# A change to a kernel

A Trainium2 kernel in Tile. Each change is traced through the code before it is run; then its result is given, and at the end why.

## The inputs

From the reference program:

~~~python
kernel_name = 'mk_sandwich_d1_jaxref_r4_7a4c79'
_drawn_inputs = setup_inputs
def setup_inputs(seed: int=0):
    np.random.seed(seed)
    _w = jnp.asarray
    def _L0_attn_setup():
        import jax, jax.numpy as jnp
        import numpy as np
        B, N, D = (8, 256, 256)
        H = 16
        HD = D // H
        key = jax.random.key(seed)
        ks = jax.random.split(key, 5)
        s = 0.02
        return {'x': jax.random.normal(ks[0], (B, N, D), dtype=jnp.float32), 'w_attn': jax.random.normal(ks[1], (D, 3 * D), dtype=jnp.float32) * s, 'b_attn': jnp.zeros((3 * D,), dtype=jnp.float32), 'w_proj': jax.random.normal(ks[2], (D, D), dtype=jnp.float32) * s, 'b_proj': jnp.zeros((D,), dtype=jnp.float32)}
    _L0_attn_in = _L0_attn_setup()
    def _L0_ffn_setup():
        import jax, jax.numpy as jnp
        import numpy as np
        D_IN, D_HID = (256, 1024)
        def _ternary(key, shape):
            return jax.random.randint(key, shape, -1, 2).astype(jnp.float32)
        def _tlin(x, w, s):
            return jnp.einsum('bsi,oi->bso', x, w) * s
        key = jax.random.key(seed)
        ks = jax.random.split(key, 12)
        inv = lambda fan: 1.0 / np.sqrt(fan).astype(np.float32)
        return {'x': jax.random.normal(ks[0], (4, 512, D_IN), dtype=jnp.float32), 'w1_w': _ternary(ks[1], (D_HID, D_IN)), 'w1_s': jax.random.uniform(ks[2], (D_HID,), dtype=jnp.float32) * inv(D_IN), 'w2_w': _ternary(ks[3], (D_HID, D_IN)), 'w2_s': jax.random.uniform(ks[4], (D_HID,), dtype=jnp.float32) * inv(D_IN), 'h1_w': _ternary(ks[5], (D_HID, D_HID)), 'h1_s': jax.random.uniform(ks[6], (D_HID,), dtype=jnp.float32) * inv(D_HID), 'h2_w': _ternary(ks[7], (D_HID, D_HID)), 'h2_s': jax.random.uniform(ks[8], (D_HID,), dtype=jnp.float32) * inv(D_HID), 'w3_w': _ternary(ks[9], (D_IN, D_HID)), 'w3_s': jax.random.uniform(ks[10], (D_IN,), dtype=jnp.float32) * inv(D_HID)}
    _L0_ffn_in = _L0_ffn_setup()
    _d = {'L0_attn_x': _L0_attn_in['x'], 'L0_attn_w_attn': _L0_attn_in['w_attn'], 'L0_attn_b_attn': _L0_attn_in['b_attn'], 'L0_attn_w_proj': _L0_attn_in['w_proj'], 'L0_attn_b_proj': _L0_attn_in['b_proj'], 'L0_ffn_w1_w': _L0_ffn_in['w1_w'], 'L0_ffn_w1_s': _L0_ffn_in['w1_s'], 'L0_ffn_w2_w': _L0_ffn_in['w2_w'], 'L0_ffn_w2_s': _L0_ffn_in['w2_s'], 'L0_ffn_h1_w': _L0_ffn_in['h1_w'], 'L0_ffn_h1_s': _L0_ffn_in['h1_s'], 'L0_ffn_h2_w': _L0_ffn_in['h2_w'], 'L0_ffn_h2_s': _L0_ffn_in['h2_s'], 'L0_ffn_w3_w': _L0_ffn_in['w3_w'], 'L0_ffn_w3_s': _L0_ffn_in['w3_s']}
    _x0 = _d['L0_attn_x']
    _d['L0_attn_x'] = jax.random.normal(jax.random.fold_in(jax.random.key(seed), 1), (1, 4096, 256), dtype=_x0.dtype)
    del _x0
    return _d
def setup_inputs(seed=0):
    import zlib
    import numpy as np
    out = dict(_drawn_inputs(seed))
    spreads = {'L0_attn_b_attn': (0.0, 0.1), 'L0_attn_b_proj': (0.0, 0.1)}
    factors = {}
    for name, (base, spread) in spreads.items():
        noise = np.random.default_rng([zlib.crc32(name.encode()), seed]).standard_normal(out[name].shape)
        drawn = base * np.exp(spread * noise) if base else spread * noise
        out[name] = jnp.asarray(drawn.astype(out[name].dtype))
    for name, factor in factors.items():
        out[name] = (out[name] * factor).astype(out[name].dtype)
    return out
~~~

## The kernel

This version passes the check below. Parts that the changes do not touch are left out, as marked.

~~~python
from collections import deque
from contextlib import ExitStack
import concourse.bass as bass
import concourse.tile as tile
from concourse import mybir
from concourse._compat import with_exitstack
from concourse.masks import make_identity
F32 = mybir.dt.float32
F32R = mybir.dt.float32r
AF = mybir.ActivationFunctionType
ALU = mybir.AluOpType
AX = mybir.AxisListType
PSUM = bass.MemoryType.PSUM
P = 128
QB = 512
NT = QB // P
# ... lines 17 to 20 left out
class Background:
    def __init__(self):
        self.work = deque()
    def add(self, name, gen, size, first=False):
        self.work.insert(0 if first else len(self.work), [name, gen, size])
    def step(self):
        while self.work:
            head = self.work[0]
            head[2] = max(head[2] - 1, 0)
            if next(head[1], False) is not False:
                return
            self.work.popleft()
    def pace(self, left):
        for _ in range(-(-sum(size for *_, size in self.work) // left)):
            self.step()
    def finish(self, name=None):
        while self.work and (name is None or any(w[0] == name for w in self.work)):
            self.step()
@with_exitstack
def sandwich_kernel(
# ... lines 41 to 55 left out
    w3: bass.AP,
    w3_s: bass.AP,
    out: bass.AP,
):
    nc = tc.nc
    S, D = x.shape
    F = w1.shape[1]
    H = 16
    HD = D // H
    HW = 32
    VW = HD + 1
    G = H // 4
    NB = S // QB
    DC = D // P
# ... lines 70 to 76 stand in the diff
    stat = ctx.enter_context(tc.tile_pool(name="stat", bufs=3))
    def rows(src, j):
        return src[j * QB : (j + 1) * QB, :].rearrange("(t p) d -> p t d", p=P)
    def load_block(j, src=x):
        t = xpool.tile([P, NT, D], F32, tag="x", name=f"x{j}")
        nc.sync.dma_start(out=t, in_=rows(src, j))
        return t
    x1 = [
        scratch.tile([QB, D], F32, tag=f"x1_{j}", name=f"x1_{j}") for j in range(NB)
    ]
    xb = {j: load_block(j) for j in range(2)}
    flag = ctx.enter_context(tc.tile_pool(name="flag", bufs=1)).tile(
        [1, 1], mybir.dt.int32, tag="flag", name="flag"
    )
    sources = {"w1": w1, "w2": w2, "h1": h1, "h2": h2, "w3": w3}
    rounded = {
        key: scratch.tile(list(src.shape), F32, tag=f"r_{key}", name=f"r_{key}")
        for key, src in sources.items()
    }
    ident = const.tile([P, P], F32, tag="ident", name="ident")
    make_identity(nc, ident)
    neghalf = const.tile([P, NT], F32, tag="neghalf", name="neghalf")
    nc.gpsimd.memset(neghalf, -0.5)
    def layernorm_stats(src, mv, t):
        st = stat.tile([P, nc.vector.BN_STATS_DIM], F32, tag="bn", name="bn")
        nc.vector.bn_stats(st, src)
        nc.vector.bn_aggr(mv[:, t, :], st)
    def layernorm_rstd(mv):
        ve = stat.tile([P, NT], F32, tag="ve", name="ve")
        nc.vector.tensor_scalar_add(ve, mv[:, :, 1], EPS)
        rstd = stat.tile([P, NT], F32, tag="rstd", name="rstd")
        nc.gpsimd.tensor_tensor(rstd, ve, neghalf, ALU.pow)
        return rstd
    def normalize(dst, src, mv, rstd, t, engine=nc.vector):
# ... lines 111 to 123 stand in the diff
        def bank(name):
# ... lines 125 to 134 stand in the diff
        )
        bv = aw.tile([P, DC], F32, tag="bv", name="bv")
        nc.scalar.dma_start(out=bv, in_=b_attn[2 * D : 3 * D].rearrange("(c p) -> p c", p=P))
        bqk = aw.tile([P, 2 * DC], F32, tag="bqk", name="bqk")
        nc.scalar.dma_start(out=bqk, in_=b_attn[0 : 2 * D].rearrange("(s p) -> p s", p=P))
        nc.vector.tensor_scalar(bqk[:, 0:DC], bqk[:, 0:DC], SCALE, None, ALU.mult)
        two = aw.tile([P, 1], F32, tag="two", name="two")
        nc.vector.tensor_reduce(
            two,
            ident.rearrange("p (h e) -> p h e", e=HW)[:, :, 0:2],
            AX.XY,
            ALU.add,
        )
        identr = aw.tile([P, P], F32R, tag="identr", name="identr")
# ... lines 149 to 157 stand in the diff
        nc.gpsimd.affine_select(
            out=mask[:, QB - P : QB],
            in_=mask[:, QB - P : QB],
            compare_op=ALU.is_ge,
            fill=NEG,
            base=0,
# ... lines 164 to 166 left out
        kT, vb, qT, mT = [], [], {}, {}
        halves_of = {
            (s, j): scratch.tile([H, 2, HD, QB], F32, tag=f"{s}_{j}", name=f"{s}_{j}")
            for s in ("k", "qh", "ql")
            for j in range(NB)
        }
        def features(j, s, c, engine):
            i = "qk".index(s)
            ps = two_banks(f"p{s}_{j}_{c}")[:, 0, :]
# ... lines 176 to 187 stand in the diff
                AF.Identity,
# ... lines 189 to 214 stand in the diff
        def prep(j, engine=nc.gpsimd):
            xj = xb[j] if j in xb else load_block(j)
            for _ in range(3):
                yield True
            mv = stat.tile([P, NT, 2], F32, tag="mv", name=f"mv_{j}")
# ... lines 220 to 226 stand in the diff
            nc.gpsimd.memset(v_j[:, :, H * VW :], 0.0)
            v_heads = v_j[:, :, 0 : H * VW].rearrange("p t (h e) -> p t h e", e=VW)
            nc.gpsimd.memset(v_heads[:, :, :, HD:VW], 1.0)
# ... lines 230 to 236 stand in the diff
            for c in range(DC):
                for t in range(NT):
                    nc.tensor.transpose(
                        ps[:, c, t * P : (t + 1) * P], xj[:, t, c * P : (c + 1) * P], ident
                    )
            nc.scalar.copy(xT, ps)
            yield True
            for s in "kq":
                for c in range(DC):
                    features(j, s, c, engine)
                    yield True
            for half in range(0, NT, 2):
                ps = two_banks(f"pv_{j}_{half}")[:, 0, :].rearrange("p (t f) -> p t f", t=2)
                for t in range(2):
                    for c in range(DC):
                        nc.tensor.matmul(
                            ps[:, t, :],
                            lhsT=xT[:, c, (half + t) * P : (half + t + 1) * P],
                            rhs=wv[:, c, :],
                            start=(c == 0),
                            stop=(c == DC - 1),
                        )
                nc.scalar.copy(
                    v_heads[:, half : half + 2, :, 0:HD],
                    ps.rearrange("p t (h d) -> p t h d", d=HD),
# ... lines 262 to 268 stand in the diff
            neg = stat.tile([P, NT, 4], F32, tag="neg", name=f"neg_{j}_{g}")
            for t in range(NT):
                mx = stat.tile([P, 4, NB], F32, tag="mx", name=f"mx_{j}_{g}_{t}")
                for c in range(j + 1):
                    n = QB if c < j else (t + 1) * P
                    yield [(j, g, t, c, pr, n, mx, neg, mcol) for pr in (1, 0)]
        class MaxUnit:
            passes = 2
            def __init__(self, j, g, t, c, pr, n, mx, neg, mcol):
                self.at = j, g, t, c, pr
                self.n, self.mx, self.neg, self.mcol = n, mx, neg, mcol
                self.ps = {h: bank(f"pm_{j}_{g}_{t}_{c}_{h}") for h in (2 * pr, 2 * pr + 1)}
                self.diagonal = c == j
            def one_pass(self, m):
                j, g, t, c, pr = self.at
                n = self.n
                for h, ps in self.ps.items():
                    r = slice(h * HW, (h + 1) * HW)
# ... lines 287 to 293 stand in the diff
            def finish(self):
                j, g, t, c, pr = self.at
                n = self.n
                for h, ps in self.ps.items():
                    if not self.diagonal:
                        nc.vector.tensor_reduce(
                            self.mx[:, h, c : c + 1], ps[:, 0:n], AX.X, ALU.max
                        )
                        continue
                    nc.vector.tensor_tensor_reduce(
                        out=ps[:, 0:n],
                        in0=ps[:, 0:n],
                        in1=mask[:, QB - n : QB],
                        scale=1.0,
                        scalar=-3.0e38,
                        op0=ALU.add,
                        op1=ALU.max,
                        accum_out=self.mx[:, h, c : c + 1],
                    )
                if not (self.diagonal and pr == 0):
                    return False
                neg, mcol = self.neg, self.mcol
                nc.vector.tensor_reduce(
                    neg[:, t, :], self.mx[:, :, 0 : j + 1], AX.X, ALU.max, negate=True
                )
                if t < NT - 1:
                    return False
                high = stat.tile([P, NT, 4], F32R, tag="high", name=f"high_{j}_{g}")
                nc.vector.tensor_copy(high, neg)
                nc.vector.tensor_copy(mcol[:, :, 0:P:HW], high)
                nc.vector.tensor_tensor(mcol[:, :, 1:P:HW], neg, high, ALU.subtract)
                return True
            def to_rows(self):
                j, g = self.at[:2]
                ps = two_banks(f"pmt_{j}_{g}")[:, 0, :]
                for t in range(NT):
                    nc.tensor.matmul(
                        ps[:, t * P : (t + 1) * P],
# ... lines 332 to 336 left out
                mrow = wk2.tile([P, QB], F32R, tag="mrow", name=f"mrow_{j}_{g}")
                nc.vector.tensor_copy(mrow, ps)
                mT[j, g] = mrow
        class ScoreUnit:
            passes = 3
# ... lines 342 to 348 stand in the diff
            def one_pass(self, m):
                j, g, kt, pr = self.at
                a = ones if m == 2 else self.k
                b = mT[j, g] if m == 2 else qT[j, g][m]
                for i in range(2):
                    r = slice((2 * pr + i) * HW, (2 * pr + i + 1) * HW)
                    nc.tensor.matmul(
                        self.ps[:, i, self.q0 :],
# ... lines 357 to 361 left out
            def finish(self):
                j, g, kt, pr = self.at
                q0 = self.q0
                e = ep.tile([P, 2, QB], F32, tag="e", name=f"e_{j}_{g}_{kt}_{pr}")
                nc.scalar.activation(e[:, :, q0:], self.ps[:, :, q0:], AF.Exp)
                if self.diagonal:
                    at = e[:, :, q0 : q0 + P]
                    nc.gpsimd.affine_select(
                        out=at,
                        in_=at,
                        compare_op=ALU.is_ge,
                        fill=0.0,
                        base=0,
                        pattern=[[0, 2], [1, P]],
                        channel_multiplier=-1,
                    )
                return e
        class Values:
# ... lines 380 to 382 left out
            def add(self, j, g, kt, q0, es, now):
                mid = (q0 + QB) // 2
                for half in ((q0, mid), (mid, QB)):
                    self.queue.append((now + LAG, j, g, kt, half, es))
            def step(self, now):
                if not self.queue or self.queue[0][0] > now:
                    return
                _, j, g, kt, (lo, hi), es = self.queue.popleft()
                last = NT * (j + 1) - 1
                if self.av is None:
                    self.av = ps_av.tile([P, QB], F32, tag="av", name=f"av_{j}_{g}")
                for h in range(4):
                    o = (4 * g + h) * VW
                    nc.tensor.matmul(
                        self.av[h * HW : (h + 1) * HW, lo:hi],
                        lhsT=vb[kt // NT][:, kt % NT, o : o + HW],
                        rhs=es[h // 2][:, h % 2, lo:hi],
                        start=(kt == 0 and lo == 0),
                        stop=(kt == last and hi == QB),
                    )
                if kt == last and hi == QB:
                    av_sb = wk1.tile([P, QB], F32, tag="av_sb", name=f"av_sb_{j}_{g}")
# ... lines 405 to 475 stand in the diff
        PW = 256
        fit = aw.tile([P, PW], F32, tag="fit", name="fit")
        nc.gpsimd.memset(fit, 1.0)
        def halve_weights():
            places = [
                (key, (slice(c * P, (c + 1) * P), slice(o, o + PW)))
                for key, src in sources.items()
                for c in range(src.shape[0] // P)
                for o in range(0, src.shape[1], PW)
            ]
            loaded, done = deque(), deque()
            def load(key, at):
                w = wk2.tile([P, PW], F32, tag="wc", name="wc")
                nc.sync.dma_start(out=w, in_=sources[key][at])
                loaded.append(w)
            def store():
                key, at, hi = done.popleft()
# ... lines 493 to 495 left out
            for n, (key, at) in enumerate(places):
# ... lines 497 to 501 left out
                hi = wk2.tile([P, PW], F32R, tag="wh", name="wh")
                nc.gpsimd.tensor_copy(hi, w)
                nc.gpsimd.tensor_tensor(w, w, hi, ALU.subtract)
                nc.gpsimd.tensor_scalar(w, w, 0.0, None, ALU.is_equal)
                nc.gpsimd.tensor_tensor(fit, fit, w, ALU.mult)
                done.append((key, at, hi))
                yield True
            store()
        def count_low():
            col = stat.tile([P, 1], F32, tag="col", name="col")
            nc.vector.tensor_reduce(col, fit, AX.X, ALU.add)
            ps = two_banks("pcol")[:, 0, :]
            nc.tensor.transpose(ps[0:1, 0:P], col, ident)
            total = stat.tile([1, 1], F32, tag="total", name="total")
            nc.vector.tensor_reduce(total, ps[0:1, 0:P], AX.X, ALU.add)
# ... lines 517 to 533 stand in the diff
        stream = (pair for item in items for pair in maxima(*item))
        rows_due = deque()
        def issue(*units):
            for m in range(3):
                for unit in units:
# ... lines 539 to 541 left out
            for unit in units:
                done = unit.finish()
                if unit.passes == 3:
                    left.append(done)
                elif done:
                    rows_due.append((now + 4, unit))
            return left
        def rows_of(limit):
# ... lines 550 to 555 stand in the diff
            nc.tensor.matmul(
                ps,
                lhsT=bv[:, c : c + 1].to_broadcast([P, P]),
                rhs=wp[:, c, :],
                start=(c == 0),
                stop=(c == DC - 1),
            )
        nc.vector.tensor_tensor(bp, bp, ps, ALU.add)
        for j in range(2):
            for _ in prep(j, (nc.vector, nc.gpsimd)[j]):
                pass
            if j == 0:
                for n in range(2):
                    queries(*items[n])
        while issued < first[1] + LEAD:
            for args in next(stream):
                issue(MaxUnit(*args))
            issued += 1
        rows_of(now + 4)
        for n, (j, g) in enumerate(items):
            if n + 2 < len(items):
# ... lines 577 to 582 stand in the diff
                if (g, kt) == (0, 2) and j + 2 < NB:
                    bg.add(("prep", j + 2), prep(j + 2), PREP)
                due = begun + (goal - begun) * (kt + 1) // count[n] - issued
                pairs = [next(stream) for _ in range(due)]
                issued += due
                es = []
                if pairs:
                    for pr in range(2):
                        score = ScoreUnit(j, g, kt, pr)
                        es += issue(score, MaxUnit(*pairs[0][pr]))
                        values.step(now + pr)
# ... lines 594 to 596 left out
                else:
                    es = issue(ScoreUnit(j, g, kt, 0), ScoreUnit(j, g, kt, 1))
                    values.step(now)
                    values.step(now + 1)
                now += 2
                values.add(j, g, kt, max(kt - NT * j, 0) * P, es, now - 1)
                rows_of(now)
                bg.pace(count[n] - kt + count[n] * max(G - 2 - g, 0))
                if j > 0 and kt % 4 == 2 and kt < NT * j:
# ... lines 606 to 613 stand in the diff
            now += 1
        bg.finish()
    def load_scale(pool, src, tag):
        s = pool.tile([P, FC], F32, tag=tag, name=tag)
        nc.gpsimd.dma_start(out=s, in_=src.rearrange("(c p) -> p c", p=P))
        return s
    fs = ctx.enter_context(tc.tile_pool(name="fs", bufs=1))
    s1 = load_scale(fs, w1_s, "s1")
    s2 = load_scale(fs, w2_s, "s2")
    sh1 = load_scale(fs, h1_s, "sh1")
    sh2 = load_scale(fs, h2_s, "sh2")
# ... lines 625 to 712 stand in the diff
                    nc.vector.scalar_tensor_tensor(
# ... lines 714 to 731 stand in the diff
                    for c in range(FC):
# ... lines 733 to 740 stand in the diff
                    nc.vector.tensor_tensor(y[:, t, :], ps[:, 0:D], s3, ALU.mult)
                    layernorm_stats(y[:, t, :], mv, t)
                rstd = layernorm_rstd(mv)
                for t in range(NT):
                    normalize(y[:, t, :], y[:, t, :], mv, rstd, t)
                    nc.gpsimd.tensor_tensor(y[:, t, :], y[:, t, :], xb[j][:, t, :], ALU.add)
# ... lines 747 to 775 left out
        nc.dram_tensor(k, v.shape, mybir.dt.from_np(v.dtype), kind="ExternalInput").ap()
# ... lines 777 to 783 left out
~~~

## The check

Each version is built for the chip and then run in the instruction-level simulator with its race detector on. The run must end, and the outputs must be finite and agree with the reference within bounds. A version can fail by a data race, a semaphore race, a deadlock, NaN or inf, wrong values, a read of memory that it has not written, or a refusal by the build. The simulator fills memory that was never written with NaN and refuses most reads of bytes that still belong to an earlier tile. Tile gives a tile its slot at its first write; tiles of one tag take their slots in the order in which the code first writes them, while other ready work may be reordered; a deadlock over slots is found when the kernel is built. The race detector takes semaphore waits and drains, with what follows from them, as order. Queue order serves between TensorE's matmuls and transposes, except in the row-tile case below; on another engine it does not order a compute instruction's write after an earlier compute instruction's read, whatever the distance. It also counts as data races, when nothing orders them, two engines on one PSUM bank and 32-partition quadrant, reads included; two matmuls from different row tiles of one tiling mode into one bank and quadrant; and two Pool instructions in which different Q7 cores both read or both write the same 16 partitions, the cores being counted from each operand's start partition. A wait on an engine's compute instruction covers its earlier compute instructions. Most reads of SBUF or PSUM bytes last written under another tensor's name are refused, padding included.

## Change 1, to the kernel above

~~~diff
--- before.py
+++ after.py
@@ -70,7 +70,7 @@
     FC = F // P
     SCALE = HD ** -0.5
     const = ctx.enter_context(tc.tile_pool(name="const", bufs=1))
-    xpool = ctx.enter_context(tc.tile_pool(name="xpool", bufs=2))
+    xpool = ctx.enter_context(tc.tile_pool(name="xpool", bufs=3))
     scratch = ctx.enter_context(
         tc.tile_pool(name="scratch", bufs=1, space=bass.MemoryType.DRAM)
     )
@@ -111,13 +111,117 @@
         engine.tensor_scalar(
             dst, src, mv[:, t, 0:1], rstd[:, t : t + 1], ALU.subtract, ALU.mult
         )
+    pieces = ctx.enter_context(tc.tile_pool(name="pieces", bufs=1))
+    def piece(tag, name, dtype=F32):
+        return pieces.tile([P, QB], dtype, tag=tag, name=name)
+    def weight_pieces(key, tags):
+        return {
+            (c, o): piece(tag, f"{key}_{c}_{o}", F32R) for (c, o), tag in tags.items()
+        }
+    spare = [f"{t}{i}" for t in ("wqk", "full", "hi", "lo") for i in range(2)]
+    TAGS = {key: {(c, o): spare.pop(0) for c in range(DC) for o in range(2)} for key in ("w1", "w2")}
+    for key, g in (("h1", 0), ("h2", 2)):
+        TAGS[key] = {(c, o): f"k{c}_{g + o}" for o in range(2) for c in range(FC)}
+    def load_pieces(src, tiles):
+        for (c, o), t in tiles.items():
+            nc.sync.dma_start(
+                out=t.bitcast(F32), in_=src[c * P : (c + 1) * P, o * QB : (o + 1) * QB]
+            )
+    wp = const.tile([P, DC, D], F32, tag="wp", name="wp")
+    bp = const.tile([P, D], F32, tag="bp", name="bp")
+    weighed = [scratch.tile([G, P, QB], F32, tag=f"av_{j}", name=f"avd_{j}") for j in range(NB)]
+    inverse = [scratch.tile([H, QB], F32, tag=f"inv_{j}", name=f"invd_{j}") for j in range(NB)]
+    PREP, PROJECT, NORM = 22, 20, 12
+    def project(j, room):
+        xj = load_block(j)
+        sums = stat.tile([P, H * QB // P], F32, tag="sums", name=f"sums_{j}")
+        heads = weighed[j].rearrange("g (h e) n -> (g h) e n", e=HW)
+        nc.sync.dma_start(out=sums, in_=heads[:, HD, :].rearrange("h (a n) -> h a n", a=8))
+        for _ in range(3):
+            yield True
+        nc.vector.reciprocal(sums, sums)
+        yield True
+        nc.sync.dma_start(out=inverse[j].rearrange("h (a n) -> (h a) n", a=8), in_=sums)
+        oT, inv = room.features(j)
+        for c in range(DC):
+            mine = slice(8 * c, 8 * (c + 1))
+            nc.sync.dma_start(out=oT[:, c, :], in_=heads[mine, 0:HD, :])
+            nc.sync.dma_start(
+                out=inv[:, c, :],
+                in_=inverse[j][mine, None, :].to_broadcast([8, HD, QB]),
+            )
+        for _ in range(4):
+            yield True
+        for c in range(DC):
+            nc.gpsimd.tensor_tensor(oT[:, c, :], oT[:, c, :], inv[:, c, :], ALU.mult)
+            yield True
+        for _ in range(2):
+            yield True
+        y = room.tokens(j)
+        mv = stat.tile([P, NT, 2], F32, tag="mv", name=f"mvy_{j}")
+        for half in range(0, NT, 2):
+            ps = room.bank(f"py_{j}_{half}").rearrange("p (t f) -> p t f", t=2)
+            for t in range(2):
+                for c in range(DC):
+                    nc.tensor.matmul(
+                        ps[:, t, :],
+                        lhsT=oT[:, c, (half + t) * P : (half + t + 1) * P],
+                        rhs=wp[:, c, :],
+                        start=(c == 0),
+                        stop=(c == DC - 1),
+                    )
+            nc.vector.tensor_tensor(
+                y[:, half : half + 2, :],
+                ps,
+                bp[:, None, :].to_broadcast([P, 2, D]),
+                ALU.add,
+            )
+            for t in range(2):
+                layernorm_stats(y[:, half + t, :], mv, half + t)
+            yield True
+        rstd = layernorm_rstd(mv)
+        for t in range(NT):
+            normalize(y[:, t, :], y[:, t, :], mv, rstd, t, nc.gpsimd)
+            nc.gpsimd.tensor_tensor(y[:, t, :], y[:, t, :], xj[:, t, :], ALU.add)
+            yield True
+        nc.sync.dma_start(out=rows(x1[j], 0), in_=y)
+        yield True
+    def norm_block(j, room, done):
+        xj = xb[j] = load_block(0, x1[j])
+        for _ in range(3):
+            yield True
+        mv = stat.tile([P, NT, 2], F32, tag="mv", name=f"mvf_{j}")
+        for t in range(NT):
+            layernorm_stats(xj[:, t, :], mv, t)
+            yield True
+        rstd = layernorm_rstd(mv)
+        xh = room.tokens(j)
+        for t in range(NT):
+            normalize(xh[:, t, :], xj[:, t, :], mv, rstd, t)
+        yield True
+        pts = [room.bank(f"ptf_{j}_{c}") for c in range(DC)]
+        for c in range(DC):
+            for t in range(NT):
+                nc.tensor.transpose(
+                    pts[c][:, t * P : (t + 1) * P], xh[:, t, c * P : (c + 1) * P], ident
+                )
+        done(pts)
+        yield True
+    ALL_ENGINES = {
+        mybir.EngineType.PE,
+        mybir.EngineType.Pool,
+        mybir.EngineType.DVE,
+        mybir.EngineType.Activation,
+        mybir.EngineType.SP,
+    }
+    xT0 = const.tile([P, DC, QB], F32, tag="xT0", name="xT0")
     with ExitStack() as actx:
         aw = actx.enter_context(tc.tile_pool(name="aw", bufs=1))
         kv = actx.enter_context(tc.tile_pool(name="kv", bufs=1))
         wk2 = actx.enter_context(tc.tile_pool(name="wk2", bufs=2))
         wk1 = actx.enter_context(tc.tile_pool(name="wk1", bufs=1))
         qp = actx.enter_context(tc.tile_pool(name="qp", bufs=3))
-        ep = actx.enter_context(tc.tile_pool(name="ep", bufs=6))
+        ep = actx.enter_context(tc.tile_pool(name="ep", bufs=5))
         ps_s = actx.enter_context(tc.tile_pool(name="ps_s", bufs=2, space=PSUM))
         ps_av = actx.enter_context(tc.tile_pool(name="ps_av", bufs=1, space=PSUM))
         ps_m = actx.enter_context(tc.tile_pool(name="ps_m", bufs=3, space=PSUM))
@@ -125,10 +229,16 @@
             return ps_m.tile([P, 512], F32, tag="m", name=name)
         def two_banks(name):
             return ps_s.tile([P, 2, QB], F32, tag="s", name=name)
-        wqk = aw.tile([P, DC, 2 * D], F32, tag="wqk", name="wqk")
-        nc.scalar.dma_start(
-            out=wqk, in_=w_attn[:, 0 : 2 * D].rearrange("(c p) f -> p c f", p=P)
-        )
+        class Room:
+            def bank(self, name):
+                return two_banks(name)[:, 0, :]
+            def features(self, j):
+                return [wk1.tile([P, DC, QB], F32, tag=t, name=f"{t}_{j}") for t in ("o", "inv")]
+            def tokens(self, j):
+                return wk1.tile([P, NT, D], F32, tag="y", name=f"y_{j}")
+        wqk = [piece(f"wqk{d}", f"wqk{d}") for d in range(DC)]
+        for d in range(DC):
+            nc.scalar.dma_start(out=wqk[d], in_=w_attn[d * P : (d + 1) * P, 0 : 2 * D])
         wv = aw.tile([P, DC, D], F32, tag="wv", name="wv")
         nc.scalar.dma_start(
             out=wv, in_=w_attn[:, 2 * D : 3 * D].rearrange("(c p) f -> p c f", p=P)
@@ -149,9 +259,7 @@
         nc.vector.tensor_copy(identr, ident)
         ones = aw.tile([P, P], F32R, tag="ones", name="ones")
         nc.vector.tensor_copy(ones, two.to_broadcast([P, P]))
-        wp = aw.tile([P, DC, D], F32, tag="wp", name="wp")
         nc.scalar.dma_start(out=wp, in_=w_proj.rearrange("(c p) f -> p c f", p=P))
-        bp = aw.tile([P, D], F32, tag="bp", name="bp")
         nc.scalar.dma_start(out=bp, in_=b_proj.partition_broadcast(P))
         mask = aw.tile([P, QB], F32, tag="mask", name="mask")
         nc.gpsimd.memset(mask, 0.0)
@@ -176,12 +284,12 @@
             for d in range(DC):
                 nc.tensor.matmul(
                     ps,
-                    lhsT=wqk[:, d, i * D + c * P : i * D + (c + 1) * P],
+                    lhsT=wqk[d][:, i * D + c * P : i * D + (c + 1) * P],
                     rhs=xTs[j][:, d, :],
                     start=(d == 0),
                     stop=(d == DC - 1),
                 )
-            full = wk2.tile([P, QB], F32, tag="full", name=f"full{s}_{j}_{c}")
+            full = piece(f"full{c % 2}", f"full{s}_{j}_{c}")
             nc.scalar.activation(
                 full,
                 ps,
@@ -189,26 +297,26 @@
                 bias=bqk[:, i * DC + c : i * DC + c + 1],
                 scale=1.0 if i else SCALE,
             )
-            hi = wk2.tile([P, QB], F32R, tag="hi", name=f"hi{s}_{j}_{c}")
-            engine.tensor_copy(hi, full)
-            lo = wk2.tile([P, QB], F32R, tag="lo", name=f"lo{s}_{j}_{c}")
-            engine.tensor_tensor(lo, full, hi, ALU.subtract)
+            hi = piece(f"hi{c % 2}", f"hi{s}_{j}_{c}")
+            engine.tensor_copy(hi.bitcast(F32R), full)
+            lo = piece(f"lo{c % 2}", f"lo{s}_{j}_{c}")
+            engine.tensor_tensor(lo.bitcast(F32R), full, hi.bitcast(F32R), ALU.subtract)
             for half, part in enumerate((hi, lo)):
                 places = [("k", half)] if i else [(("qh", "ql")[half], d) for d in range(2)]
                 for key, d in places:
                     nc.sync.dma_start(
-                        out=halves_of[key, j][8 * c : 8 * (c + 1), d], in_=part.bitcast(F32)
+                        out=halves_of[key, j][8 * c : 8 * (c + 1), d], in_=part
                     )
         def load_rows(dst, key, j, g):
             nc.sync.dma_start(
-                out=dst.bitcast(F32),
+                out=dst,
                 in_=halves_of[key, j][4 * g : 4 * (g + 1)].rearrange("h s d n -> (h s d) n"),
             )
         def queries(j, g):
             parts = []
             for tag in ("qh", "ql"):
                 q = qp.tile([P, QB], F32R, tag=tag, name=f"{tag}_{j}_{g}")
-                load_rows(q, tag, j, g)
+                load_rows(q.bitcast(F32), tag, j, g)
                 parts.append(q)
             qT[j, g] = parts
         xTs = {}
@@ -220,7 +328,7 @@
             for t in range(NT):
                 layernorm_stats(xj[:, t, :], mv, t)
                 yield True
-            k_j = kv.tile([P, G, QB], F32R, tag=f"k{j}", name=f"k{j}")
+            k_j = [piece(f"k{j}_{g}", f"k{j}_{g}", F32R) for g in range(G)]
             kT.append(k_j)
             v_j = kv.tile([P, NT, H * VW + HD], F32, tag=f"v{j}", name=f"v{j}")
             vb.append(v_j)
@@ -230,7 +338,8 @@
             rstd = layernorm_rstd(mv)
             for t in range(NT):
                 normalize(xj[:, t, :], xj[:, t, :], mv, rstd, t, engine)
-            for _ in range(4):
+                yield True
+            for _ in range(3):
                 yield True
             xT = xTs[j] = wk1.tile([P, DC, QB], F32, tag="T", name=f"xT_{j}")
             ps = two_banks(f"pt_{j}")
@@ -262,7 +371,7 @@
                 )
                 if half == 0:
                     for g in range(G):
-                        load_rows(k_j[:, g, :], "k", j, g)
+                        load_rows(k_j[g].bitcast(F32), "k", j, g)
                 yield True
         def maxima(j, g):
             mcol = mcols[g % 2]
@@ -287,7 +396,7 @@
                     nc.tensor.matmul(
                         ps[:, 0:n],
                         lhsT=qT[j, g][m][r, t * P : (t + 1) * P],
-                        rhs=kT[c][r, g, 0:n],
+                        rhs=kT[c][g][r, 0:n],
                         start=(m == 0),
                         stop=(m == 1),
                     )
@@ -342,7 +451,7 @@
             def __init__(self, j, g, kt, pr):
                 self.at = j, g, kt, pr
                 c, tt = divmod(kt, NT)
-                self.k = kT[c][:, g, tt * P : (tt + 1) * P]
+                self.k = kT[c][g][:, tt * P : (tt + 1) * P]
                 self.diagonal = c == j
                 self.q0 = tt * P if self.diagonal else 0
                 self.ps = ps_s.tile([P, 2, QB], F32, tag="s", name=f"s_{j}_{g}_{kt}_{pr}")
@@ -405,71 +514,8 @@
                     nc.scalar.copy(av_sb, self.av)
                     self.av = None
                     nc.sync.dma_start(out=weighed[j][g], in_=av_sb)
-                    if g == G - 1:
-                        bg.add(("project", j), project(j), PROJECT)
-        weighed = [
-            scratch.tile([G, P, QB], F32, tag=f"av_{j}", name=f"avd_{j}") for j in range(NB)
-        ]
-        inverse = [
-            scratch.tile([H, QB], F32, tag=f"inv_{j}", name=f"invd_{j}") for j in range(NB)
-        ]
-        PREP, PROJECT = 19, 16
-        def project(j):
-            xj = load_block(j)
-            sums = stat.tile([P, H * QB // P], F32, tag="sums", name=f"sums_{j}")
-            heads = weighed[j].rearrange("g (h e) n -> (g h) e n", e=HW)
-            nc.sync.dma_start(
-                out=sums, in_=heads[:, HD, :].rearrange("h (a n) -> h a n", a=8)
-            )
-            for _ in range(3):
-                yield True
-            nc.vector.reciprocal(sums, sums)
-            yield True
-            nc.sync.dma_start(out=inverse[j].rearrange("h (a n) -> (h a) n", a=8), in_=sums)
-            oT = wk1.tile([P, DC, QB], F32, tag="o", name=f"oT_{j}")
-            inv = wk1.tile([P, DC, QB], F32, tag="inv", name=f"inv_{j}")
-            for c in range(DC):
-                mine = slice(8 * c, 8 * (c + 1))
-                nc.sync.dma_start(out=oT[:, c, :], in_=heads[mine, 0:HD, :])
-                nc.sync.dma_start(
-                    out=inv[:, c, :],
-                    in_=inverse[j][mine, None, :].to_broadcast([8, HD, QB]),
-                )
-            for _ in range(4):
-                yield True
-            for c in range(DC):
-                nc.gpsimd.tensor_tensor(oT[:, c, :], oT[:, c, :], inv[:, c, :], ALU.mult)
-                yield True
-            for _ in range(2):
-                yield True
-            y = wk1.tile([P, NT, D], F32, tag="y", name=f"y_{j}")
-            mv = stat.tile([P, NT, 2], F32, tag="mv", name=f"mvy_{j}")
-            for half in range(0, NT, 2):
-                ps = two_banks(f"py_{j}_{half}")[:, 0, :].rearrange("p (t f) -> p t f", t=2)
-                for t in range(2):
-                    for c in range(DC):
-                        nc.tensor.matmul(
-                            ps[:, t, :],
-                            lhsT=oT[:, c, (half + t) * P : (half + t + 1) * P],
-                            rhs=wp[:, c, :],
-                            start=(c == 0),
-                            stop=(c == DC - 1),
-                        )
-                nc.vector.tensor_tensor(
-                    y[:, half : half + 2, :],
-                    ps,
-                    bp[:, None, :].to_broadcast([P, 2, D]),
-                    ALU.add,
-                )
-                for t in range(2):
-                    layernorm_stats(y[:, half + t, :], mv, half + t)
-                yield True
-            rstd = layernorm_rstd(mv)
-            for t in range(NT):
-                normalize(y[:, t, :], y[:, t, :], mv, rstd, t, nc.gpsimd)
-                nc.gpsimd.tensor_tensor(y[:, t, :], y[:, t, :], xj[:, t, :], ALU.add)
-            nc.sync.dma_start(out=rows(x1[j], 0), in_=y)
-            yield True
+                    if g == G - 1 and j < NB - 1:
+                        bg.add(("project", j), project(j, room), PROJECT)
         mcols = [aw.tile([P, NT, P], F32R, tag=f"mcol{i}", name=f"mcol{i}") for i in range(2)]
         for mcol in mcols:
             nc.gpsimd.memset(mcol.bitcast(F32), 0.0)
@@ -517,17 +563,11 @@
             nc.vector.tensor_scalar(flag, total, float(P * PW), None, ALU.is_lt)
         bg = Background()
         halving = halve_weights()
-        actx.enter_context(
-            tc.manual_schedule(
-                engines={
-                    mybir.EngineType.PE,
-                    mybir.EngineType.Pool,
-                    mybir.EngineType.DVE,
-                    mybir.EngineType.Activation,
-                    mybir.EngineType.SP,
-                }
-            )
-        )
+        actx.enter_context(tc.manual_schedule(engines=ALL_ENGINES))
+        room = Room()
+        def first_features(pts):
+            for c in range(DC):
+                nc.scalar.copy(xT0[:, c, :], pts[c])
         items = [(j, g) for j in range(NB) for g in range(G)]
         count = [NT * (j + 1) for j, g in items]
         first = [sum(count[:n]) for n in range(len(items) + 1)]
@@ -550,6 +590,7 @@
             while rows_due and rows_due[0][0] <= limit:
                 rows_due.popleft()[1].to_rows()
         values = Values()
+        W = {}
         issued = now = 0
         ps = two_banks("pb")[:, 0, 0:D]
         for c in range(DC):
@@ -577,6 +618,21 @@
                 queries(*items[n + 2])
             if g == G - 1 and j + 2 < NB:
                 bg.finish(("prep", j + 2))
+            if (j, g) == (NB - 2, 0):
+                for key in ("w1", "w2"):
+                    W[key] = weight_pieces(key, TAGS[key])
+                    load_pieces(rounded[key], W[key])
+            if (j, g) == (NB - 1, G - 2):
+                for _ in halving:
+                    pass
+                W["h1"] = weight_pieces("h1", TAGS["h1"])
+                load_pieces(rounded["h1"], W["h1"])
+                bg.add(("norm", 0), norm_block(0, room, first_features), NORM)
+            if (j, g) == (NB - 1, G - 1):
+                W["h2"] = weight_pieces(
+                    "h2", {a: t for a, t in TAGS["h2"].items() if a[1] == 0}
+                )
+                load_pieces(rounded["h2"], W["h2"])
             begun = issued
             goal = min(first[min(n + 2, len(items))] + LEAD, first[-1])
             for kt in range(count[n]):
@@ -606,8 +662,6 @@
                     next(halving, None)
             rows_of(now + 2)
             if n == len(items) - 2:
-                for _ in halving:
-                    pass
                 count_low()
         while values.queue:
             values.step(now)
@@ -625,88 +679,93 @@
     s3 = fs.tile([P, D], F32, tag="s3", name="s3")
     nc.gpsimd.dma_start(out=s3, in_=w3_s.partition_broadcast(P))
     def feed_forward(halves):
-        DT = F32R if halves else F32
         parts = 2 if halves else 1
         with ExitStack() as fctx:
             fw = fctx.enter_context(tc.tile_pool(name="fw", bufs=1))
+            f1 = fctx.enter_context(tc.tile_pool(name="f1", bufs=1))
             f2 = fctx.enter_context(tc.tile_pool(name="f2", bufs=2))
             hp = fctx.enter_context(tc.tile_pool(name="hp", bufs=2 if halves else 3))
             ps_f = fctx.enter_context(tc.tile_pool(name="ps_f", bufs=6, space=PSUM))
             ps_t = fctx.enter_context(tc.tile_pool(name="ps_t", bufs=2, space=PSUM))
-            def load_weights(key, eng, pieces=1):
-                src = rounded[key] if halves else sources[key]
-                k, n = src.shape[0] // P, src.shape[1]
-                w = fw.tile([P, k, n], DT, tag=key, name=f"{key}_{parts}")
-                raw = w.bitcast(F32) if halves else w
-                view = src.rearrange("(c p) f -> p c f", p=P)
-                step = n // pieces
-                for i in range(pieces):
-                    s = slice(i * step, (i + 1) * step)
-                    eng.dma_start(out=raw[:, :, s], in_=view[:, :, s])
-                return w
-            w1_sb = load_weights("w1", nc.sync, 2)
-            w2_sb = load_weights("w2", nc.scalar, 2)
-            h1_sb = load_weights("h1", nc.sync, 4)
-            h2_sb = load_weights("h2", nc.scalar, 4)
-            w3_sb = load_weights("w3", nc.sync)
+            fctx.enter_context(tc.manual_schedule(engines=ALL_ENGINES))
+            def single(ap):
+                return ap.bitcast(F32R) if halves else ap
+            class Room:
+                def bank(self, name):
+                    return ps_t.tile([P, QB], F32, tag="t", name=f"{name}_{parts}")
+                def features(self, j):
+                    return [
+                        t for i in range(parts, 3) for t in activations(DC, f"oi{i}_{parts}")
+                    ]
+                def tokens(self, j):
+                    return f1.tile([P, NT, D], F32, tag="y", name=f"yn_{j}_{parts}")
+            w3_r = fw.tile([P, FC, D], F32R, tag="w3", name=f"w3_{parts}")
+            w3_sb = w3_r.bitcast(F32)
+            if halves:
+                last = weight_pieces("h2", {a: t for a, t in TAGS["h2"].items() if a[1] == 1})
+                load_pieces(rounded["h2"], last)
+                tiles = {**W, "h2": {**W["h2"], **last}}
+            nc.sync.dma_start(
+                out=w3_sb, in_=(rounded if halves else sources)["w3"].rearrange("(c p) f -> p c f", p=P)
+            )
+            def weights(key, oc, kc):
+                if halves:
+                    at = slice(oc % 4 * P, (oc % 4 + 1) * P)
+                    return [tiles[key][c, oc // 4][:, at] for c in range(kc)]
+                w = f2.tile([P, FC, P], F32, tag="raw", name=f"{key}_{oc}")
+                src = sources[key][:, oc * P : (oc + 1) * P]
+                nc.sync.dma_start(out=w[:, 0:kc, :], in_=src.rearrange("(c p) f -> p c f", p=P))
+                return [w[:, c, :] for c in range(kc)]
             def activations(n, name):
-                if not halves:
-                    return (hp.tile([P, n, QB], F32, tag=f"h{n}", name=name),)
-                return tuple(
-                    hp.tile([P, n, QB], F32R, tag=f"h{n}{p}", name=f"{name}{p}") for p in "hl"
-                )
+                return [
+                    hp.tile([P, n, QB], F32, tag=f"h{n}{p}", name=f"{name}{p}")
+                    for p in "hl"[:parts]
+                ]
             def settle(dst, c, full):
                 if halves:
-                    hi, lo = dst
-                    nc.vector.tensor_copy(hi[:, c, :], full)
-                    nc.vector.tensor_tensor(lo[:, c, :], full, hi[:, c, :], ALU.subtract)
+                    hi, lo = (single(d[:, c, :]) for d in dst)
+                    nc.vector.tensor_copy(hi, full)
+                    nc.vector.tensor_tensor(lo, full, hi, ALU.subtract)
             def chunk(dst, c, name):
                 if not halves:
                     return dst[0][:, c, :]
                 return f2.tile([P, QB], F32, tag="full", name=name)
-            def norm_block(j):
-                xj = xb[j] = load_block(0, x1[j])
-                mv = stat.tile([P, NT, 2], F32, tag="mv", name=f"mvf{parts}_{j}")
-                for t in range(NT):
-                    layernorm_stats(xj[:, t, :], mv, t)
-                rstd = layernorm_rstd(mv)
-                xT = activations(DC, f"xTf{parts}_{j}")
-                pts = [
-                    ps_t.tile([P, QB], F32, tag="t", name=f"ptf{parts}_{j}_{c}")
-                    for c in range(DC)
-                ]
-                for t in range(NT):
-                    xh = f2.tile([P, D], F32, tag="xhf", name=f"xhf{parts}_{j}_{t}")
-                    normalize(xh, xj[:, t, :], mv, rstd, t)
+            xTs = {}
+            def keep_features(j):
+                def done(pts):
+                    xT = xTs[j] = activations(DC, f"xTf{parts}_{j}")
                     for c in range(DC):
-                        nc.tensor.transpose(
-                            pts[c][:, t * P : (t + 1) * P], xh[:, c * P : (c + 1) * P], ident
-                        )
-                for c in range(DC):
-                    nc.scalar.copy(xT[0][:, c, :], pts[c])
-                    if halves:
-                        nc.vector.tensor_tensor(
-                            xT[1][:, c, :], pts[c], xT[0][:, c, :], ALU.subtract
-                        )
-                return xT
-            def linear(w, oc, src, kc, name):
+                        nc.scalar.copy(single(xT[0][:, c, :]), pts[c])
+                        if halves:
+                            nc.vector.tensor_tensor(
+                                single(xT[1][:, c, :]),
+                                pts[c],
+                                single(xT[0][:, c, :]),
+                                ALU.subtract,
+                            )
+                return done
+            def linear(key, oc, src, kc, name):
                 ps = ps_f.tile([P, QB], F32, tag="f", name=name)
+                w = weights(key, oc, kc)
                 for c in range(kc):
                     for i, part in enumerate(src):
                         nc.tensor.matmul(
                             ps,
-                            lhsT=w[:, c, oc * P : (oc + 1) * P],
-                            rhs=part[:, c, :],
+                            lhsT=w[c],
+                            rhs=single(part[:, c, :]),
                             start=(c == 0 and i == 0),
                             stop=(c == kc - 1 and i == parts - 1),
                         )
                 return ps
-            xT = norm_block(0)
+            room, bg = Room(), Background()
+            keep_features(0)([xT0[:, c, :] for c in range(DC)])
+            bg.add("project", project(NB - 1, room), PROJECT)
             for j in range(NB):
+                xT = xTs[j]
                 ha = activations(FC, f"ha{parts}_{j}")
                 for oc in range(FC):
-                    za = linear(w1_sb, oc, xT, DC, f"za{parts}_{j}_{oc}")
-                    zb = linear(w2_sb, oc, xT, DC, f"zb{parts}_{j}_{oc}")
+                    za = linear("w1", oc, xT, DC, f"za{parts}_{j}_{oc}")
+                    zb = linear("w2", oc, xT, DC, f"zb{parts}_{j}_{oc}")
                     sl = f2.tile([P, QB], F32, tag="sl", name=f"sl{parts}_{j}_{oc}")
                     nc.scalar.activation(sl, za, AF.Silu, scale=s1[:, oc : oc + 1])
                     h = chunk(ha, oc, f"fa{parts}_{j}_{oc}")
@@ -714,18 +773,23 @@
                         h, zb, s2[:, oc : oc + 1], sl, ALU.mult, ALU.mult
                     )
                     settle(ha, oc, h)
+                    bg.step()
+                if j + 1 < NB:
+                    bg.add("norm", norm_block(j + 1, room, keep_features(j + 1)), NORM)
                 src = ha
-                for layer, (w, sc) in enumerate(((h1_sb, sh1), (h2_sb, sh2))):
-                    if layer == 1 and j + 1 < NB:
-                        xT = norm_block(j + 1)
+                for layer, (key, sc) in enumerate((("h1", sh1), ("h2", sh2))):
                     hb = activations(FC, f"hb{parts}_{j}_{layer}")
                     for oc in range(FC):
-                        z = linear(w, oc, src, FC, f"z{parts}_{j}_{layer}_{oc}")
+                        z = linear(key, oc, src, FC, f"z{parts}_{j}_{layer}_{oc}")
                         h = chunk(hb, oc, f"fb{parts}_{j}_{layer}_{oc}")
                         nc.scalar.activation(h, z, AF.Gelu, scale=sc[:, oc : oc + 1])
                         settle(hb, oc, h)
+                        bg.step()
+                        if j == 0:
+                            bg.step()
                     src = hb
-                y = f2.tile([P, NT, D], F32, tag="yf", name=f"yf{parts}_{j}")
+                bg.finish()
+                y = f1.tile([P, NT, D], F32, tag="yf", name=f"yf{parts}_{j}")
                 mv = stat.tile([P, NT, 2], F32, tag="mv", name=f"mvo{parts}_{j}")
                 for t in range(NT):
                     ps = ps_f.tile([P, QB], F32, tag="f", name=f"pyf{parts}_{j}_{t}")
@@ -733,8 +797,8 @@
                         for i, part in enumerate(src):
                             nc.tensor.matmul(
                                 ps[:, 0:D],
-                                lhsT=part[:, c, t * P : (t + 1) * P],
-                                rhs=w3_sb[:, c, :],
+                                lhsT=single(part[:, c, t * P : (t + 1) * P]),
+                                rhs=(w3_r if halves else w3_sb)[:, c, :],
                                 start=(c == 0 and i == 0),
                                 stop=(c == FC - 1 and i == parts - 1),
                             )
~~~

### Trace

1. The diff, in order:
   - `xpool` goes from 2 to 3 slots.
   - A `pieces` pool is added: one slot per tag, 2 KiB tiles, tags `wqk*`, `full*`, `hi*`, `lo*`, `k{j}_{g}`.
   - `wp`, `bp` and a new `xT0` go to `const`. `project` and `norm_block` move outward and take a `room`.
   - `ep` goes from 6 to 5.
   - `wqk` and `k_j` are split into pieces. `full`, `hi` and `lo` leave `wk2`, and bitcasts change sides.
   - `prep` yields more. `project(7)` leaves the attention part.
   - Weight loads into old pieces start at (6,0), (7,2) and (7,3). `norm_block(0)` is queued at (7,2), and halving is drained there.
   - `feed_forward` uses the pieces, a manual schedule, pools `fw/f1/f2/hp`, and a `Background` for `project(7)` and the norms.

2. Attention space in bytes, tags padded to 32.
   - const 512+32+2048+1024+4096 = 7712; xpool 12288.
   - stat 3*(32*4+64+128+64+64+256) = 2112; flag 32.
   - pieces 40*2048 = 81920.
   - aw 2048+96+512+512+2048+4096+1024 = 10336.
   - kv 8*4608 = 36864; wk2 2*(2048+1024+1024) = 8192.
   - wk1 4*4096+2048 = 18432; qp 12288; ep 5*4096 = 20480.
   - Sum 210656. The Trainium skill (SBUF) gives about 208 KiB usable, so about 2,200 bytes are left.

3. Feed-forward space with halves.
   - The common part (const, xpool, stat, flag, pieces) is 104064. fs adds 4*32+1024 = 1152, fw 8192, f1 2*4096 = 8192, f2 2*(2048+2048) = 8192.
   - hp is 2*(4096+4096+16384+16384) = 81920. The sum is 211712, so about 1,100 are left.
   - Without halves, hp is 3*20480 = 61440 and f2 is 2*(4096+2048) = 12288: smaller.
   - PSUM: ps_f 6 + ps_t 2 = 8 banks. Both layouts fit.

4. Are the weight pieces written over live data? `TAGS["w1"]` takes wqk0, wqk1, full0, full1; w2 takes hi0, hi1, lo0, lo1. Their last attention users are in `features` of block 7. `prep(7)` is added at j=5, kt=2, and `bg.finish(("prep", 7))` runs at (5,3), so at (6,0) every reader is traced. With one slot per tag the DMA waits for the release.

5. h1 uses k{c}_0 and k{c}_1 at (7,2). Scores for g=0,1 of j=7 are traced, and the maxima stream ran beyond them (`goal` reaches `first[n+2]+LEAD`). The first half of h2 uses k{c}_2 at (7,3), after group 2. The second half uses k{c}_3 inside `feed_forward`. c runs 0..7, matching NB = FC = 8, so each tag exists and no later kT read touches an overwritten piece.

6. Is `rounded` complete before each load? Places are 8+8+32+32+8 = 88, with w1 and w2 first. Halving steps for j=1..5 are 4*(1+2+3+4+5) = 60, well above 16. After `for _ in halving` at (7,2) its closing `store()` has run, before the h1 load. `count_low` comes at the end of item 30 = (7,2), after the drain.

7. Indices and dtypes. `tiles[key][c, oc // 4][:, at]` with oc=5 reads columns 128:256 of half 1, which is global 640:768: correct. Non-halves weights load `w[:, 0:kc, :]` and read the same c. DMAs see F32 on both sides, so there is no cast on the sync queue. `hi.bitcast(F32R)` is written with rounding and read as F32 under the same tile. Matmul operands are both F32R, or both F32.

8. `features` rotation: order k0, k1, q0, q1 gives tags 0,1,0,1, the same depth as the former two slots.

9. Does `ep` with 5 slots cycle? Exp number N reuses tile N-5. Entries of kt become ready at 2kt+1+LAG, and the second half runs at 2kt+2+LAG. For odd N the freeing step is N-3+LAG; for even N it is N-4+LAG. The step at N sits behind score N and ahead of score N+2 on the PE and reads only older tiles, so LAG up to 3 has no cycle. LAG is on a left-out line. With 6 slots the worst case was N-4+LAG, so one step of margin goes; the printed lines show no failure.

10. `norm_block(0)` takes both `ps_s` slots for `pts`. The scores holding them have exps traced earlier. The ACT copies follow in the same step, before the next score. No cycle arises.

11. `xT0`: `bg.finish()` closes attention, so `first_features` has written both chunks. Each feed-forward copies from it. `project(6)` and `norm_block(0)` share tag `y` with one slot, but the queue is first in, first out, so the first user ends first.

12. Slots of tag "x" in feed-forward. `xb[0]` is read by both calls, so it may stay live through the whole of whichever branch comes first. Tiles are then xb0, x7 of `project`, x_1; in j=1 x_2 needs a slot while x_1 is held, and x7 is released. In j=2 x_3 takes that of x_1. At most three are live. Free slots come from a pool, so a pinned xb0 does not block the tag.

13. `hp` with halves, tag h2h: xT_0, oi2, xT_1. xT_1 is first written after all `linear("w1")` and `linear("w2")` of j=0 are traced. `range(2,3)` gives two tiles (h, l); `range(1,3)` gives two tiles of one part in three slots. For h8, hb of layer 1 reuses ha, which layer 0 has finished reading. All releases precede in trace order, so the fixed engine order holds.

14. Is project(7) finished before its block is used? Its inputs `weighed[7]` are stored in attention after `values.queue` empties. It runs at j=0 and is closed by `bg.finish()`; `x1[7]` is read by `norm_block(7)` at j=6. `xTs[j+1]` exists before the next `xT = xTs[j]` for the same reason.

15. Engines and banks: Pool touches only SBUF tiles in `project`. In `bank()` the two halves of a py tile are completed one group after another, so the Trainium skill's rule on two open groups in one bank (PSUM page) is not touched. PSUM tiles from `ps_t` are distinct banks from `ps_f`.

16. Weighing: no fault follows from the printed lines. The riskiest accesses are the third "x" tile with `xb[0]` live over both branches, closed by `bufs=3` and the finished project; and the tight space, closed by about 1,100 bytes left. LAG against five `e` slots and the manual schedule inside the feed-forward branches rest partly on left-out lines. The forecast is a pass.

Verdict before the run: it passes the check (chance of passing: 75 in 100).

### Result

The version passed the check. It also gave the right result on a Trainium2 chip.

## Why change 1 passed

A near version deadlocked:

~~~text
DeadlockException: Deadlock detected!
Tile w1_raw_0_0_32560 (needed by I-32600, InstDMACopy from kernel.py::127) is waiting for a slot of tag 'wqk0' of pool 'pieces' (bufs=1); all of that tag's slots are held by w1_0_0_17268.
If the tiles on a line above must be live at the same time, raise bufs= for their tag or give some of them another tag.
  line 842, in kernel: with tile.TileContext(nc) as tc:
~~~

From that version to this one (the hunks that bear on the fault; 2 others are left out):

~~~diff
--- before.py
+++ after.py
@@ -706,14 +706,15 @@
                 load_pieces(rounded["h2"], last)
                 tiles = {**W, "h2": {**W["h2"], **last}}
-            else:
-                tiles = {key: weight_pieces(f"{key}_raw", TAGS[key], F32) for key in TAGS}
-                for key in tiles:
-                    load_pieces(sources[key], tiles[key])
             nc.sync.dma_start(
                 out=w3_sb, in_=(rounded if halves else sources)["w3"].rearrange("(c p) f -> p c f", p=P)
             )
-            def weight(key, c, oc):
-                w = tiles[key][c, oc // 4][:, oc % 4 * P : (oc % 4 + 1) * P]
-                return w
+            def weights(key, oc, kc):
+                if halves:
+                    at = slice(oc % 4 * P, (oc % 4 + 1) * P)
+                    return [tiles[key][c, oc // 4][:, at] for c in range(kc)]
+                w = f2.tile([P, FC, P], F32, tag="raw", name=f"{key}_{oc}")
+                src = sources[key][:, oc * P : (oc + 1) * P]
+                nc.sync.dma_start(out=w[:, 0:kc, :], in_=src.rearrange("(c p) f -> p c f", p=P))
+                return [w[:, c, :] for c in range(kc)]
             def activations(n, name):
                 return [
@@ -746,9 +747,10 @@
             def linear(key, oc, src, kc, name):
                 ps = ps_f.tile([P, QB], F32, tag="f", name=name)
+                w = weights(key, oc, kc)
                 for c in range(kc):
                     for i, part in enumerate(src):
                         nc.tensor.matmul(
                             ps,
-                            lhsT=weight(key, c, oc),
+                            lhsT=w[c],
                             rhs=single(part[:, c, :]),
                             start=(c == 0 and i == 0),
~~~

The riskiest place is the reuse of the `pieces` tags. Each has one slot (`bufs=1`). `W["w1"]` takes `wqk0` during attention, and the `halves` variant of `feed_forward` reads that tile through `tiles = {**W, ...}`.

The near version's other variant also claimed the same tags, with `weight_pieces(f"{key}_raw", TAGS[key], F32)`. The message shows this: `w1_raw_0_0_32560` waits for `wqk0`, whose only slot is held by `w1_0_0_17268`. The holder must survive at least until its last accessor, in the `halves` variant. Likely the release stands behind the waiting load. The lines that call the variants are left out, so their order is not shown.

The passing version drops that `else`. `weights` streams each raw column block into `f2.tile([P, FC, P], F32, tag="raw", ...)`, a two-slot tag private to the call. Each `linear` takes one such tile and finishes its matmuls with it, so a slot frees without help from the other variant. No `pieces` tag is asked for in the raw variant.

The same cross-variant hold exists for `xb[0]` in tag `x`, and three slots leave two for the blocks that rotate.

The rule is from the message: a tile waits while every slot of its tag is held.

The trace in hindsight. Steps 4, 5 and 12 carry the pass. Steps 4 and 5 close the piece overwrites, and step 12 sees that `xb[0]` spans both variants. That lifetime was never applied to the `pieces` tags. Steps 3 and 7 use the raw streaming tile only for size and indices, so the main risk is only partly closed.

Step 14 is false in "stored in attention after `values.queue` empties". Each group's store is traced at its own last popped entry: groups 0 to 2 before the final drain, group 3 in the step that pops the last entry.

Recounted and holding: 210656 and 211712 bytes, 88 places, 60 halving steps.

Step 9 rests on the unprinted `LAG`. The result settles that five `e` slots suffice, and that both layouts build.

To carry over. When two variants of a code section follow a prologue that preloads tiles for only one of them, check for each one-slot tag whether the other variant also claims it while the preloaded tile is still live. Private, rotating tiles in the other variant avoid that wait.
